# A change to a kernel

A Trainium2 kernel in raw Bass. Each change is traced through the code before it is run; then its result is given, and at the end why.

## The inputs

The reference program's inputs, by name, type and shape:

~~~text
x: float32 [3125, 256]
src: int32 [53125]
dst: int32 [53125]
edge_type_4: int32 [53125]
L0_gnn_W: float32 [256, 256]
L0_gnn_a_l: float32 [1, 4, 64]
L0_gnn_a_r: float32 [1, 4, 64]
L0_ffn_attention_mask: float32 [8, 1, 1, 256]
L0_ffn_wr: float32 [256, 1]
L0_ffn_br: float32 [1]
L0_ffn_w1: float32 [256, 1024]
L0_ffn_b1: float32 [1024]
L0_ffn_w2: float32 [1024, 256]
L0_ffn_b2: float32 [256]
L1_gnn_self_W: float32 [256, 256]
L1_gnn_self_b: float32 [256]
L1_gnn_rel_W: float32 [4, 256, 256]
L1_ffn_router_w: float32 [8, 256]
L1_ffn_w1: float32 [8, 256, 256]
L1_ffn_b1: float32 [8, 256]
L1_ffn_w2: float32 [8, 256, 256]
L1_ffn_b2: float32 [8, 256]
~~~

## The kernel

This version passes the check below. Parts that the changes do not touch are left out, as marked.

~~~python
import itertools
from contextlib import ExitStack
import concourse.bass as bass
from concourse import mybir
ALU = mybir.AluOpType
ACT = mybir.ActivationFunctionType
AX = mybir.AxisListType.X
F32 = mybir.dt.float32
F16 = mybir.dt.float16
BF16 = mybir.dt.bfloat16
I32 = mybir.dt.int32
U16 = mybir.dt.uint16
# ... lines 13 to 16 left out
D = 256
NP = 125
NT = N // NP
# ... lines 20 to 32 left out
GRP = 8
GROUPS = COLS // GRP
TILES_B = (E + NT * 127) // 128
GROUPS_B = (TILES_B + GRP - 1) // GRP
COLS_B = GROUPS_B * GRP
# ... lines 38 to 52 left out
CHUNKS = ((0, 9), (9, 17))
LOAD = 4
AW = 260
U5 = 5
SPANS = ((0, 112), (112, NP))
STORE = 16 * len(SPANS)
SETS = NT // U5
# ... lines 60 to 95 left out
def build(nc, x, src, dst, etype, W, a_l, a_r, wr, br, w1, b1, w2, b2,
          self_W, self_b, rel_W, router, mw1, mb1, mw2, mb2, out):
    ctx = ExitStack()
    sem = lambda name: ctx.enter_context(nc.semaphore(name))
    sems = lambda name, n: [sem(f"{name}_{k}") for k in range(n)]
    ps = ctx.enter_context(nc.psum_tensor("ps", [128, 8, 512], F32))
# ... lines 102 to 109 left out
    ident, ones, before, upto, lower, iota_n = (base.tile(n, [128, 128]) for n in ("ident", "ones", "before", "upto", "lower", "iota_n"))
# ... lines 111 to 113 left out
    xa = base.tile("xa", [NP, NT, D])
# ... lines 115 to 120 left out
    first_root = base.tile("first_root", [1, 1])
    mean, var, tmp25, rstd, nmr = (base.tile(n, [NP, NT]) for n in ("mean", "var", "tmp25", "rstd", "nmr"))
    xs = base.tile("xs", [NP, U5, D])
    xt = base.tile("xt", [128, U5, 2, NP])
# ... lines 125 to 147 left out
    tile_f, pos = ({g: low.tile(f"{n}_{g}", [NP, EC]) for g in "ab"} for n in ("tile_f", "pos"))
# ... lines 149 to 162 left out
    in_tile = {g: m.bitcast(BF16)[:, 0:NT * EC].rearrange("p (q e) -> p q e", e=EC) for g, m in (
        ("a", acc[:, :]), ("b", xa[:, :, :].rearrange("p t d -> p (t d)")))}
# ... lines 165 to 206 left out
    xb = wide[0:NP, :].rearrange("p (t d) -> p t d", d=D)
# ... lines 208 to 217 left out
    s1, s2 = (end.tile(n, [NP, NT]) for n in ("s1", "s2"))
# ... lines 219 to 235 left out
    hot_ec = wide[0:NP, 0:2 * NT * MOE_TILES].bitcast(F16).rearrange("p (k t v c) -> p k t v c", k=2, v=2, c=MOE_TILES)
    w1_flat = w1b[:, :, :].rearrange("p e n -> p (e n)")
    vector_step, scalar_step, pool_step = sem("vector_step"), sem("scalar_step"), sem("pool_step")
    vn, an, pn = Steps(), Steps(), Steps()
    pool_ready = sem("pool_ready")
    CONSTS, ABD, HRL, GMAX, ACC1, ONES1, IOTAS = range(1, 8)
    src_in, dst_in, typ_in, w_in, a_in, x_in = (sem(n) for n in ("src_in", "dst_in", "typ_in", "w_in", "a_in", "x_in"))
    ffn_in, rel_in, moe_in = sem("ffn_in"), sem("rel_in"), sem("moe_in")
    tiles_marked, totals_made, bases_ready = sem("tiles_marked"), sem("totals_made"), sem("bases_ready")
    rank_made, rank_read = sem("rank_made"), sem("rank_read")
    ends_turned, reach_ready, reach_summed = sem("ends_turned"), sem("reach_ready"), sem("reach_summed")
    planned, slots_ready = sem("sorts_planned"), sem("slots_ready")
    var_ready, root_done, norm_ready = sem("var_ready"), sem("root_done"), sem("norm_ready")
    w_turned_p, w_turned_a, wa_made, wa_copied = (sem(n) for n in ("w_turned_p", "w_turned_a", "wa_made", "wa_copied"))
    x_normed, x_turned, xt_copied = sem("x_normed"), sem("x_turned"), sem("xt_copied")
    h_made, h_copied, rows_stored = sem("h_made"), sem("h_copied"), sems("rows_stored", U5)
    rows_hot = {g: sem(f"rows_hot_{g}") for g in "ab"}
    cols_hot = {g: sem(f"cols_hot_{g}") for g in "ab"}
    weighed = {g: sem(f"payloads_weighed_{g}") for g in "ab"}
    moved = {g: sem(f"columns_moved_{g}") for g in "ab"}
    sort_closed = sem("sort_closed")
    slots_cleared, words_ready, words_back = (sem(n) for n in ("slots_cleared", "words_ready", "words_back"))
    parts_ready, gm_ready = sem("hl_parts_ready"), sem("gm_ready")
    s_gath = sems("gathered", RING)
    hot_ready, hot_turned, hot_copied = sem("hot_ready"), sem("hot_turned"), sem("hot_copied")
    picked, pick_summed, scored, exp_done = sem("picked"), sem("pick_summed"), sem("scored"), sem("exp_done")
    rows_weighed = sem("rows_weighed")
    summed = {g: sem(f"pairs_summed_{g}") for g in "ab"}
    added = {g: sem(f"pairs_added_{g}") for g in "ab"}
    acc_normed, x1_made, x_added, dotted = sem("acc_normed"), sem("x1_made"), sem("x_added"), sem("dotted")
    wcol_ready, wcol_turned, wrow_ready, w_stored, wall_in = (
        sem(n) for n in ("wcol_ready", "wcol_turned", "wrow_ready", "w_stored", "wall_in"))
    up_made, gelu_done, down_made, ffn_copied, b2_added, x2_made = (
        sem(n) for n in ("up_made", "gelu_done", "down_made", "ffn_copied", "b2_added", "x2_made"))
    y_made, y_copied = sem("y_made"), sem("y_copied")
# ... lines 271 to 277 stand in the diff
    turned, first_done, second_done, gelu_e, rows_in, staged, y_done = (
        sem(n) for n in ("turned", "first_done", "second_done", "gelu_e", "rows_in", "staged", "y_done"))
    y_put = sems("y_put", MOE_BODY)
    y_in, combined, out_stored = sems("y_in", SETS), sem("combined"), sem("out_stored")
    iota_p = ps[:, 3, 0:128]
    weight_p = lambda g: ps[:, 3, 128 + 32 * g:160 + 32 * g].rearrange("p (s h) -> p s h", h=HEADS)
    ring = lambda k: (k % DEEP) * GRP
    sent_by = lambda slot: len(range(slot, SENT, RING))
    groups_in = lambda slot: len(range(slot // GRP, GROUPS, DEEP))
    sent_b_by = lambda slot: len(range(slot, SENT_B, RING))
    filled = {"a": lambda k, slot: sent_by(slot) + k // DEEP + 1,
              "b": lambda k, slot: sent_by(slot) + groups_in(slot) + sent_b_by(slot) + k // DEEP + 1}
    matrix = lambda m: m.rearrange("(k p) n -> p k n", p=128)
    flat = lambda tile, t: tile[:, t, :]
    acc_cols = lambda t, n: acc[:, t * AW:t * AW + n]
    rows3 = lambda tile: tile.rearrange("p (s h) -> p s h", h=HEADS)
    b8 = lambda tile: tile[:, :].unsqueeze(2).to_broadcast([NP, NT, EXP])
    spread = lambda v, n: v.unsqueeze(len(v.shape)).to_broadcast([*v.shape, n])
    ALL = slice(0, NT)
    set_of = lambda i, n=1: slice(i * U5, (i + n) * U5)
    TURN = {"h": 0, "ffn": NT, "rel": 2 * NT, "self": 3 * NT, "moe": 4 * NT}
    def offsets(engine, table, at, n, top_value):
        return nc.values_load_multi_w_load_instructions(
# ... lines 301 to 306 stand in the diff
        for tile, op, cm in ((ident, ALU.is_equal, -1), (before, ALU.is_gt, -1), (upto, ALU.is_ge, -1), (lower, ALU.is_gt, 1)):
            p.affine_select(tile[:, :], ones[:, :], pattern=[[-cm, 128]], compare_op=op, fill=0.0, base=0, channel_multiplier=cm)
        for tile, n in ((iota_c, COLS), (iota_r, 128), (iota_n, 128)):
            p.iota(tile[:, :], [[1, n]], base=0, channel_multiplier=0, allow_small_or_imprecise_dtypes=True)
        p.iota(row_f[:, :], [[1, 1]], base=0, channel_multiplier=1, allow_small_or_imprecise_dtypes=True)
        p.memset(ones_b[:, :], 1.0)
        p.memset(prefix["a"][:, 0:1], 0.0)
        p.memset(zeros_e[:, :], 0.0).then_inc(pool_ready, 1)
        p.memset(a_bd[:, :, :], 0.0).then_inc(pool_ready, 1)
        p.memset(hrl[:, :, :], -3.0e38).then_inc(pool_ready, 1)
    def setup_sync(s):
        ev = lambda v: v.rearrange("(p c) -> p c", c=EC)
        s.dma_start(keys["a"][:, :], ev(src)).then_inc(src_in, 16)
        s.dma_start(keys["b"][:, :], ev(dst)).then_inc(dst_in, 16)
        for lo, hi in SPANS:
            s.dma_start(xa[lo:hi, :, :], x_rows[lo:hi, :, :]).then_inc(x_in, 16)
        s.dma_start(type_i[:, :], ev(etype)).then_inc(typ_in, 16)
        s.dma_start(w_cat[:, :, 0:D], matrix(W)).then_inc(w_in, 16)
        s.wait_ge(pool_ready, ABD)
        for table, n, dt in ((slot_tab, COLS, F32), (slot_tab_b, COLS_B, I32)):
            slots = table.rearrange("(p c) o -> p (c o)", c=n)
            for half in range(2):
                s.dma_start(slots[:, half * (n // 2):(half + 1) * (n // 2)], zeros_e[:, 0:n].bitcast(dt)).then_inc(slots_cleared, 16)
        for h in range(HEADS):
            for k, a in ((0, a_r), (4, a_l)):
                s.dma_start(a_bd[(h % 2) * HD:(h % 2 + 1) * HD, h // 2, k + h:k + h + 1],
                            a[0, h, :].rearrange("(d o) -> d o", o=1)).then_inc(a_in, 16)
    plan_bank = lambda g, h: ps[:, {"a": 4, "b": 6}[g] + h, :]
    def marks_vector(v):
        v.wait_ge(pool_ready, CONSTS)
        v.tensor_copy(above_b[:, :], before[:, :])
        v.tensor_scalar(mark_b[:, :], ident[:, :], MARK, None, ALU.mult).then_inc(vector_step, vn.up())
        v.wait_ge(vector_step, vn.n)
        v.tensor_tensor(mark_b[:, :], mark_b[:, :], above_b[:, :], ALU.add).then_inc(vector_step, vn.up())
        v.wait_ge(vector_step, vn.n)
# ... lines 342 to 347 left out
    def mark_tiles(v, g, lo, hi):
        for q in range(lo, hi):
            ins = v.tensor_scalar(in_tile[g][:, q, :], tile_f[g][:, :], float(q), None, ALU.is_equal)
        if hi == NT and lo < hi:
# ... lines 352 to 354 left out
        for h, (lo, m) in enumerate(CHAIN_HALVES):
# ... lines 356 to 377 left out
        lo, m = CHAIN_HALVES[half]
# ... lines 379 to 384 left out
    def rank_step(t, g, n, i):
        if i == 0:
            t.wait_ge(bases_ready, n + 1)
            for h, (lo, m) in enumerate(CHAIN_HALVES):
                t.matmul(plan_bank(g, h)[0:NP, 0:NT * m], ones[0:1, 0:NP], bases[g][:, :, lo:lo + m], start=True, stop=False, skip_group_check=True)
        for h, (lo, m) in enumerate(CHAIN_HALVES):
            at = lambda k: in_tile[g][:, :, k * CHAINS + lo:k * CHAINS + lo + m]
            bank = plan_bank(g, h)[0:NP, 0:NT * m]
            if i:
                t.wait_ge(rank_read, 2 * (PSTEPS * n + i - 1) + h + 1)
                t.matmul(bank, unmark_b[0:NP, 0:NP], at(i - 1), start=False, stop=False, skip_group_check=True)
                t.matmul(bank, ones_b[0:NP, 0:NP], at(i - 1), start=False, stop=False, skip_group_check=True)
            t.matmul(bank, mark_b[0:NP, 0:NP], at(i), start=False, stop=(i == PSTEPS - 1), skip_group_check=True).then_inc(rank_made, 1)
    def read_rank(v, g, n, i):
        for h, (lo, m) in enumerate(CHAIN_HALVES):
# ... lines 400 to 437 left out
    def turn_ends(t, g, n):
        t.wait_ge(rank_read, 2 * PSTEPS * (n + 1))
        t.matmul(plan_bank(g, 0)[0:NT, 0:1], ends[:, n, :], ones[0:1, 0:1], start=True, stop=True).then_inc(ends_turned, 1)
    def unit_tiles_tensor(t, g, n):
        t.wait_ge(reach_ready, n + 1)
        t.matmul(plan_bank(g, 0)[0:1, 0:units[g]], ones[0:NT, 0:1], reach[g][:, :], start=True, stop=True).then_inc(reach_summed, 1)
# ... lines 444 to 457 left out
    def norm_sums(v, at):
        v.tensor_tensor(mean[:, at], stats[:, at, 1], stats[:, at, 4], ALU.add)
        v.tensor_tensor(tmp25[:, at], stats[:, at, 1], stats[:, at, 4], ALU.subtract)
        v.tensor_tensor(var[:, at], stats[:, at, 2], stats[:, at, 5], ALU.add).then_inc(vector_step, vn.up())
        v.wait_ge(vector_step, vn.n)
        v.scalar_tensor_tensor(tmp25[:, at], tmp25[:, at], 0.25, tmp25[:, at], ALU.mult, ALU.mult)
        v.tensor_scalar(mean[:, at], mean[:, at], -0.5, None, ALU.mult)
        v.tensor_scalar(var[:, at], var[:, at], 1.0 / D, EPS, ALU.mult, ALU.add).then_inc(vector_step, vn.up())
        v.wait_ge(vector_step, vn.n)
        v.tensor_tensor(var[:, at], var[:, at], tmp25[:, at], ALU.add).then_inc(var_ready, 1)
    def norm_scale(v, n, at):
        v.wait_ge(root_done, n)
        v.reciprocal(rstd[:, at], tmp25[:, at]).then_inc(vector_step, vn.up())
        v.wait_ge(vector_step, vn.n)
        v.tensor_tensor(nmr[:, at], mean[:, at], rstd[:, at], ALU.mult).then_inc(norm_ready, 1)
    def norm_root(a, n, at):
        a.activation(first_root[:, :], ones[0:1, 0:1], ACT.Sqrt)
        a.wait_ge(var_ready, n)
        a.activation(tmp25[:, at], var[:, at], ACT.Sqrt).then_inc(root_done, 1)
    def h_weights_scalar(a):
        a.wait_ge(w_turned_p, 1)
        a.copy(w_t[:, :, :].rearrange("p j (k i) -> p j k i", k=2),
               ps[:, 0, :].rearrange("p (k j i) -> p j k i", k=2, j=2)).then_inc(w_turned_a, 1)
        a.wait_ge(wa_made, 1)
        a.copy(w_cat[:, :, D:D + 8], ps[:, 1, 0:16].rearrange("p (k c) -> p k c", k=2)).then_inc(wa_copied, 1)
    def h_steps_scalar(a):
        a.wait_ge(norm_ready, 1)
        for step in range(H_SLOTS):
            t = step
            if t < NT:
                if t >= U5:
                    a.wait_ge(x_turned, t - U5 + 1)
                a.activation(xs[:, t % U5, :], flat(xa, t), ACT.Identity, bias=nmr[:, t:t + 1], scale=rstd[:, t:t + 1]).then_inc(x_normed, 1)
            t = step - 2
            if 0 <= t < NT:
                a.wait_ge(x_turned, t + 1)
                if t >= U5:
                    a.wait_ge(h_made, t - U5 + 1)
                a.copy(xt[:, t % U5, :, :], ps[:, t % 2, 0:2 * NP].rearrange("p (k n) -> p k n", k=2)).then_inc(xt_copied, 1)
            t = step - 4
            if t >= 0:
# ... lines 499 to 501 left out
                a.copy(hbuf[:, t % U5, :], ps[0:NP, 2 + t % 2, 0:AW])
                if t == 0:
                    a.wait_ge(pool_ready, HRL)
                a.copy(hrl[0:NP, t, :], ps[0:NP, 2 + t % 2, D:264]).then_inc(h_copied, 1)
            yield
    def h_weights_tensor(t_eng):
        t_eng.wait_ge(pool_ready, CONSTS)
        t_eng.wait_ge(w_in, 16)
        for k in range(2):
            for j in range(2):
                ins = t_eng.transpose(ps[:, 0, (2 * k + j) * 128:(2 * k + j + 1) * 128], w_cat[:, k, j * 128:(j + 1) * 128], ident[:, :])
# ... lines 513 to 520 left out
    def h_steps_tensor(t_eng):
        for step in range(H_SLOTS):
            t = step - 1
            if 0 <= t < NT:
                t_eng.wait_ge(x_normed, t + 1)
                if t >= 2:
                    t_eng.wait_ge(xt_copied, t - 1)
                for k in range(2):
                    ins = t_eng.transpose(ps[:, t % 2, k * NP:(k + 1) * NP], xs[:, t % U5, k * 128:(k + 1) * 128], ident[0:NP, 0:NP])
                ins.then_inc(x_turned, 1)
            t = step - 3
            if 0 <= t < NT:
                t_eng.wait_ge(xt_copied, t + 1)
                if t >= 2:
                    t_eng.wait_ge(h_copied, t - 1)
                for k in range(2):
                    ins = t_eng.matmul(ps[0:NP, 2 + t % 2, 0:264], xt[:, t % U5, k, :], w_cat[:, k, :], start=(k == 0), stop=(k == 1))
                ins.then_inc(h_made, 1)
            yield
    def h_sync(s):
        for t in range(NT):
            s.wait_ge(h_copied, t + 1)
            for lo, hi in SPANS:
                s.dma_start(h_tab[t * NP + lo:t * NP + hi, :], hbuf[lo:hi, t % U5, :]).then_inc(rows_stored[t % U5], 16)
    def rows_hot_step(v, g, i, c):
        lo, hi = CHUNKS[c]
        n = hi - lo
# ... lines 548 to 551 left out
        v.tensor_tensor(hot_r[:, lo:hi, :], numbers.unsqueeze(1).to_broadcast([NP, n, 128]),
                        plan[g][:, 0, at:at + n].unsqueeze(2).to_broadcast([NP, n, 128]), ALU.is_equal).then_inc(rows_hot[g], 1)
    def col_hot_step(v, g, i, c, j):
        lo, hi = CHUNKS[c]
# ... lines 556 to 563 left out
        if g == "a" or j == hi - 1:
# ... lines 565 to 580 left out
    def move_step(t, g, i, c):
# ... lines 582 to 584 left out
        for j in range(*CHUNKS[c]):
            if g == "a":
                t.wait_ge(cols_hot[g], i * SORT_N + j + 1)
            for k in range(words[g]):
                ins = t.matmul(ps[:, 6 + k, 0:cols[g]], pay[:, k, j, :], hot_of[g][:, j, 0:cols[g]], start=False, stop=False, skip_group_check=True)
        ins.then_inc(moved[g], 1)
    def open_sort(t, g):
        for k in range(words[g]):
            t.matmul(ps[:, 6 + k, 0:COLS], zeros_e[0:NP, 0:128], iota_c[0:NP, :], start=True, stop=False, skip_group_check=True)
    def close_sort(t, g):
        for k in range(words[g]):
            ins = t.matmul(ps[:, 6 + k, 0:COLS], zeros_e[0:NP, 0:128], iota_c[0:NP, :], start=False, stop=True, skip_group_check=True)
# ... lines 597 to 630 left out
    def send_words(p, lo, hi):
        if lo == 0:
            p.wait_ge(words_ready, 2)
        for c in range(lo, hi):
# ... lines 635 to 671 left out
    def front_vector(v):
# ... lines 673 to 683 left out
        def measure(n):
            for t in itertools.islice(measured, n):
                v.bn_stats(stats[:, t, :], flat(xa, t)).then_inc(vector_step, vn.up())
        for i in range(PSTEPS):
            read_rank(v, "a", 0, i)
            measure(1)
        finish_places(v, "a", 0)
        finish_words(v)
        measure(NT)
        v.wait_ge(vector_step, vn.n)
        norm_sums(v, ALL)
        norm_scale(v, 1, ALL)
        for i in range(A_STEPS):
            for c in range(2):
                for _ in hot_steps(v, "a", i, c):
# ... lines 699 to 734 left out
    def plan_b_vector(v, k):
        if k < MARK_PHASES:
            per = -(-NT // MARK_PHASES)
            if k == 0:
# ... lines 739 to 745 left out
                v.wait_ge(x_normed, NT)
# ... lines 747 to 750 left out
        elif k == RANK_PHASE:
            for _ in range(3):
# ... lines 753 to 790 left out
    def attention_pool(p):
# ... lines 792 to 794 left out
        for u in range(U5):
            p.wait_ge(rows_stored[u], STORE * SETS)
# ... lines 797 to 819 left out
    def attention_vector(v):
# ... lines 821 to 828 left out
        for k in range(GROUPS):
# ... lines 830 to 849 left out
            for _ in range(2):
# ... lines 851 to 859 left out
            for _ in steps:
# ... lines 861 to 870 left out
    def copy_hots(a, k):
        for half in range(2):
            a.wait_ge(hot_turned, 2 * k + half + 1)
            a.copy(hot_t[:, k % 2, half * 4:half * 4 + 4, :], ps[0:NP, half, :].rearrange("p (s e) -> p s e", s=4)).then_inc(hot_copied, 1)
# ... lines 875 to 887 left out
    def turn_hots(t, k):
        t.wait_ge(hot_ready, k + 1)
        for half in range(2):
            if k:
                t.wait_ge(hot_copied, 2 * (k - 1) + half + 1)
            for s in range(4):
                ins = t.transpose(ps[0:NP, half, s * 128:(s + 1) * 128], hot[:, ring(k) + half * 4 + s, :], ident[:, :])
# ... lines 895 to 928 left out
    def ffn_sync(s):
# ... lines 930 to 935 left out
        for i in range(SETS):
            beside()
            for lo, hi in SPANS:
                s.dma_start(xa[lo:hi, set_of(i), :], x_rows[lo:hi, set_of(i), :]).then_inc(x_in, 16)
# ... lines 940 to 955 left out
    sent_ffn = lambda tiles, normed: min(SENT_B, SEND_FIRST + SEND_NORMED * normed + SEND_FFN * tiles)
    def ffn_pool(p):
        send_words(p, 0, SEND_FIRST)
        p.wait_ge(x_in, STORE * (1 + SETS))
        for i in range(1, SETS):
            p.wait_ge(acc_normed, i + 1)
            p.tensor_tensor(xa[:, set_of(i), :], xa[:, set_of(i), :], acc3[:, set_of(i), 0:D], ALU.add).then_inc(x1_made, 1)
        for t in range(NT):
            p.wait_ge(x_normed, TURN["ffn"] + t + 1)
            p.tensor_tensor(flat(xa, t), flat(xa, t), acc_cols(t, D), ALU.add).then_inc(x_added, 1)
            send_words(p, sent_ffn(0, t), sent_ffn(0, t + 1))
        p.wait_ge(ffn_in, FFN_IN)
        for t in range(NT):
# ... lines 969 to 971 left out
            p.tensor_tensor(acc_cols(t, D), acc_cols(t, D), b2_s[:, :], ALU.add).then_inc(b2_added, 1)
    def choose_vector(v):
# ... lines 974 to 976 left out
        for r, (_, low_bit) in enumerate(CHOICE):
# ... lines 978 to 1018 left out
    def choose_tensor(t_eng, place):
# ... lines 1020 to 1023 left out
        if n == 0:
            ins = t_eng.matmul(ps[:, 7, 0:1], ones[0:NP, :], votes[0:NP, :], start=True, stop=True)
        elif n == 1:
            ins = t_eng.transpose(ps[0:NT, 7, 128:128 + NP], level[:, :], ident[0:NP, 0:NP])
        elif n < 2 + len(CHOICE):
            tries = 2 ** CHOICE[n - 2][0]
            ins = t_eng.matmul(ps[:, 7, 254 + n:255 + n], ones[0:tries, :], chosen[0:tries, :], start=True, stop=True)
        else:
            t_eng.matmul(ps[0:NP, 7, 384:384 + NT], before[0:NP, 0:NP], level[:, :], start=True, stop=False)
            ins = t_eng.matmul(ps[0:NP, 7, 384:384 + NT], ones[0:NP, 0:NP], run[:, :], start=False, stop=True)
        ins.then_inc(wcol_turned, 1)
    def ffn_vector(v):
        rest = set_of(1, SETS - 1)
# ... lines 1037 to 1041 left out
        def divide(i):
            rows = acc3[:, set_of(i), 0:D].rearrange("p t (h d) -> p t h d", h=HEADS)
            v.tensor_tensor(rows, rows, dinv[:, set_of(i), :].unsqueeze(3).to_broadcast([NP, U5, HEADS, HD]), ALU.mult).then_inc(acc_normed, 1)
        def measure(tiles):
            for t in tiles:
                ins = v.bn_stats(stats[:, t, :], flat(xa, t))
            ins.then_inc(vector_step, vn.up())
        def dot(t):
            v.wait_ge(x_normed, TURN["ffn"] + t + 1)
            if t:
                v.wait_ge(dotted, t)
            v.scalar_tensor_tensor(junk_d[:, :], acc_cols(t, D), 1.0, wr_s[:, :], ALU.mult, ALU.mult,
                                   accum_out=w_dot[:, t:t + 1]).then_inc(dotted, 1)
        v.wait_ge(added["a"], PAIRS)
        v.wait_ge(x_in, STORE * (1 + SETS))
        inverse(set_of(0))
        divide(0)
        v.wait_ge(acc_normed, 1)
        v.tensor_tensor(xa[:, set_of(0), :], xa[:, set_of(0), :], acc3[:, set_of(0), 0:D], ALU.add).then_inc(vector_step, vn.up())
        v.wait_ge(vector_step, vn.n)
        measure(range(U5))
        v.wait_ge(vector_step, vn.n)
        norm_sums(v, set_of(0))
        inverse(rest)
        norm_scale(v, 2, set_of(0))
        for i in range(1, SETS):
            divide(i)
        for i in range(1, SETS):
            v.wait_ge(x1_made, i)
            measure(range(i * U5, (i + 1) * U5))
        v.wait_ge(vector_step, vn.n)
        norm_sums(v, rest)
        norm_scale(v, 3, rest)
        v.wait_ge(norm_ready, 3)
        def norm(t):
            v.tensor_scalar(acc_cols(t, D), flat(xa, t), rstd[:, t:t + 1], nmr[:, t:t + 1], ALU.mult, ALU.add).then_inc(x_normed, 1)
# ... lines 1078 to 1086 left out
        for i in range(SETS):
            if i == SETS - 1:
                v.wait_ge(vector_step, vn.n)
                norm_sums(v, set_of(0, SETS - 1))
                norm_scale(v, 4, set_of(0, SETS - 1))
                v.wait_ge(norm_ready, 4)
                for t in range(U5):
                    norm_tile(v, t, "rel")
            for step in range(i * U5, (i + 1) * U5 + 1):
                t = step
                if t < (i + 1) * U5:
                    v.wait_ge(b2_added, t + 1)
                    v.scalar_tensor_tensor(flat(xa, t), acc_cols(t, D), gate[:, t:t + 1], flat(xa, t), ALU.mult, ALU.add).then_inc(x2_made, 1)
                t = step - 1
                if t >= i * U5:
                    v.wait_ge(x2_made, t + 1)
                    ins = v.bn_stats(stats[:, t, :], flat(xa, t))
            ins.then_inc(vector_step, vn.up())
        v.wait_ge(vector_step, vn.n)
        norm_sums(v, set_of(SETS - 1))
        norm_scale(v, 5, set_of(SETS - 1))
        v.wait_ge(norm_ready, 5)
    ffn_turn = lambda t: ps[:, 4 + t % 2 if t < U5 else 6, 0:2 * NP]
    def ffn_scalar(a):
        def keep_turned(t):
            a.wait_ge(x_turned, TURN["ffn"] + t + 1)
            a.copy(xn_t[:, :, t * NP:(t + 1) * NP], ffn_turn(t).rearrange("p (k n) -> p k n", k=2)).then_inc(xt_copied, 1)
        norm_root(a, 2, set_of(0))
        a.wait_ge(norm_ready, 2)
        for step in range(U5 + 2):
            t = step
            if t < U5:
                a.activation(acc_cols(t, D), flat(xa, t), ACT.Identity, bias=nmr[:, t:t + 1], scale=rstd[:, t:t + 1]).then_inc(x_normed, 1)
            if step >= 2:
                keep_turned(step - 2)
        a.activation(first_root[:, :], ones[0:1, 0:1], ACT.Gelu_apprx_tanh)
        a.wait_ge(ffn_in, FFN_IN)
        for i in range(SETS):
            for c in range(HC):
                for half, (lo, n) in enumerate(SPLIT):
                    m = 16 * i + 2 * c + half
                    a.wait_ge(up_made, m + 1)
                    a.activation(hid[:, c, lo:lo + n], ps[:, m % 4, 0:n], ACT.Gelu_apprx_tanh, bias=b1_s[:, c:c + 1]).then_inc(gelu_done, 1)
                if i == 0 and c == 5:
                    norm_root(a, 3, set_of(1, SETS - 1))
            for t in range(i * U5, (i + 1) * U5):
                if t == NT - 3:
                    norm_root(a, 4, set_of(0, SETS - 1))
                if t + U5 < NT:
                    keep_turned(t + U5)
                a.wait_ge(down_made, t + 1)
                a.wait_ge(x_added, t + 1)
                a.wait_ge(dotted, t + 1)
                a.copy(acc_cols(t, D), ps[0:NP, 4 + t % 2, 0:D]).then_inc(ffn_copied, 1)
    def turn_tile(t_eng, t, stage):
        t_eng.wait_ge(x_normed, TURN[stage] + t + 1)
        if t >= 2:
            t_eng.wait_ge(xt_copied, TURN[stage] + t - 1)
        for k in range(2):
            ins = t_eng.transpose(ps[:, t % 2, k * NP:(k + 1) * NP], xs[:, t % U5, k * 128:(k + 1) * 128], ident[0:NP, 0:NP])
        ins.then_inc(x_turned, 1)
    def ffn_tensor(t_eng):
        def turn(t):
            t_eng.wait_ge(x_normed, TURN["ffn"] + t + 1)
            if 2 <= t < U5:
                t_eng.wait_ge(xt_copied, TURN["ffn"] + t - 1)
            elif t > U5:
                t_eng.wait_ge(xt_copied, TURN["ffn"] + t)
# ... lines 1155 to 1160 stand in the diff
        for i in range(SETS):
            for c in range(HC):
                for half, (lo, n) in enumerate(SPLIT):
                    m = 16 * i + 2 * c + half
                    if c == 0:
                        t_eng.wait_ge(xt_copied, TURN["ffn"] + i * U5 + (lo + n) // NP)
                    if m >= 4:
                        t_eng.wait_ge(gelu_done, m - 3)
                    for k in range(2):
                        ins = t_eng.matmul(ps[:, m % 4, 0:n], w1_s[:, k, c * 128:(c + 1) * 128],
                                           xn_t[:, k, i * U5 * NP + lo:i * U5 * NP + lo + n], start=(k == 0), stop=(k == 1))
                    ins.then_inc(up_made, 1)
                choose_tensor(t_eng, (i, "up", c))
            for u in range(U5):
                t = i * U5 + u
                if t + U5 < NT:
                    turn(t + U5)
                if t >= 2:
                    t_eng.wait_ge(ffn_copied, t - 1)
                for c in range(HC):
                    if u == 0:
                        t_eng.wait_ge(gelu_done, 16 * i + 2 * c + 1)
                    elif u == 1 and c == HC - 1:
                        t_eng.wait_ge(gelu_done, 16 * i + 16)
                    ins = t_eng.matmul(ps[0:NP, 4 + t % 2, 0:D], hid[:, c, u * NP:(u + 1) * NP], w2_s[:, c, :],
                                       start=(c == 0), stop=(c == HC - 1))
                ins.then_inc(down_made, 1)
                choose_tensor(t_eng, (i, "down", u))
    def norm_tile(v, t, stage):
        if t >= U5:
            v.wait_ge(x_turned, TURN[stage] + t - U5 + 1)
        v.tensor_scalar(xs[:, t % U5, :], flat(xa, t), rstd[:, t:t + 1], nmr[:, t:t + 1], ALU.mult, ALU.add).then_inc(x_normed, 1)
    def table_vector(v):
        for t in range(U5, NT):
            norm_tile(v, t, "rel")
        merge_words(v)
    def table_pool(p):
        p.wait_ge(norm_ready, 5)
# ... lines 1199 to 1201 left out
    def table_tensor(t_eng):
        t_eng.wait_ge(rel_in, 16 * 6)
        for step in range(NT + 1):
# ... lines 1205 to 1208 left out
            if t >= 0:
                b = 2 + 2 * (t % 2)
                t_eng.wait_ge(xt_copied, TURN["rel"] + t + 1)
                if t >= 2:
                    t_eng.wait_ge(y_copied, t - 1)
                for half in range(2):
                    for k in range(2):
                        ins = t_eng.matmul(ps[0:NP, b + half, :], xt[:, t % U5, k, :],
                                           rel_s[:, k, 2 * half:2 * half + 2, :].rearrange("p r d -> p (r d)"), start=(k == 0), stop=(k == 1))
                ins.then_inc(y_made, 1)
    def table_scalar(a):
        for step in range(NT + 1):
            if step == 2:
                norm_root(a, 5, set_of(SETS - 1))
            t = step
            if t < NT:
                a.wait_ge(x_turned, TURN["rel"] + t + 1)
                if t >= U5:
                    a.wait_ge(y_made, t - U5 + 1)
                a.copy(xt[:, t % U5, :, :], ps[:, t % 2, 0:2 * NP].rearrange("p (k n) -> p k n", k=2)).then_inc(xt_copied, 1)
            t = step - 1
            if t >= 0:
                b = 2 + 2 * (t % 2)
                a.wait_ge(y_made, t + 1)
                if t >= U5:
                    a.wait_ge(rows_stored[t % U5], STORE * (SETS + t // U5))
                a.copy(ybuf[:, t % U5, :, :].rearrange("p (a r) d -> p a (r d)", a=2), ps[0:NP, b:b + 2, :]).then_inc(y_copied, 1)
    def table_sync(s):
        y_rows = y_tab.rearrange("(r n) d -> n r d", r=REL)
        for t in range(NT):
            s.wait_ge(y_copied, t + 1)
            for lo, hi in SPANS:
                s.dma_start(y_rows[t * NP + lo:t * NP + hi, :, :], ybuf[lo:hi, t % U5, :, :]).then_inc(rows_stored[t % U5], 16)
            if t == NT - 2:
                words_b_sync(s)
    def relation_sync(s):
        bcast = lambda row, k: row.rearrange("(o d) -> o d", o=1).to_broadcast([k, row.shape[0]])
        for u in range(U5):
            s.wait_ge(rows_stored[u], STORE * 2 * SETS)
# ... lines 1248 to 1256 left out
    def relation_pool(p):
        for u in range(U5):
            p.wait_ge(rows_stored[u], STORE * 2 * SETS)
        p.wait_ge(slots_ready, 3)
        for k in range(GROUPS_B):
            gather_group(p, k, y_tab, D, "b")
    def relation_vector(v):
        v.wait_ge(slots_ready, 3)
        v.wait_ge(pool_ready, ONES1)
        v.wait_ge(rel_in, 16 * 6)
        v.wait_ge(y_copied, NT)
        v.tensor_copy(iota_p, iota_n[:, :]).then_inc(vector_step, vn.up())
        v.wait_ge(vector_step, vn.n)
        for k in range(GROUPS_B):
            one_hots(v, k, "b", rel_hot)
            at = offsets(ENG.DVE, acc_at["b"], GRP * k, GRP, (NT - 1) * AW)
            for j in range(GRP):
                add_unit(v, "b", GRP * k + j, at[j], D + 1)
            if k < NT:
                v.wait_ge(self_made, k + 1)
                v.tensor_tensor(flat(xb, k), ps[0:NP, 1, 0:D], sb_s[:, :], ALU.add).then_inc(self_added, 1)
    def relation_scalar(a):
        a.wait_ge(norm_ready, 5)
        for i in range(NT):
            a.wait_ge(x_turned, TURN["self"] + i)
            a.activation(xs[:, 0, :], flat(xa, i), ACT.Identity, bias=nmr[:, i:i + 1], scale=rstd[:, i:i + 1]).then_inc(x_normed, 1)
            a.wait_ge(x_turned, TURN["self"] + i + 1)
            if i:
                a.wait_ge(self_made, i)
            a.copy(xt[:, 0, :, :], ps[:, 0, 0:2 * NP].rearrange("p (k n) -> p k n", k=2)).then_inc(xt_copied, 1)
    def relation_tensor(t):
        t.wait_ge(pool_ready, ONES1)
        for k in range(GROUPS_B):
            if k < NT:
                t.wait_ge(x_normed, TURN["self"] + k + 1)
                if k:
                    t.wait_ge(xt_copied, TURN["self"] + k)
                for c in range(2):
                    ins = t.transpose(ps[:, 0, c * NP:(c + 1) * NP], xs[:, 0, c * 128:(c + 1) * 128], ident[0:NP, 0:NP])
                ins.then_inc(x_turned, 1)
            t.wait_ge(rel_hot, k + 1)
# ... lines 1298 to 1303 stand in the diff
                    t.wait_ge(self_added, k)
# ... lines 1305 to 1313 stand in the diff
        p.iota(dump[:, :], [[128, MOE_TILES]], base=2 * N + 2, channel_multiplier=1, allow_small_or_imprecise_dtypes=True)
        p.iota(row_id[:, :], [[1, 1]], base=1, channel_multiplier=1, allow_small_or_imprecise_dtypes=True).then_inc(pool_ready, 1)
        for t in range(NT):
# ... lines 1317 to 1354 stand in the diff
            a.wait_ge(er_col, k + 1)
            a.mul(hot_ec[:, k, :, 0, :], hot_raw[:, k, :, :], row_id[:, 0:1]).then_inc(er_row, 1)
    def route_tensor(t_eng):
        t_eng.wait_ge(moe_in, MOE_IN)
        for k in range(2):
# ... lines 1360 to 1369 stand in the diff
                    ins = t_eng.transpose(route_turn(t)[:, k * NP:(k + 1) * NP], acc[:, t * AW + k * 128:t * AW + (k + 1) * 128], ident[0:NP, 0:NP])
                ins.then_inc(x_turned, 1)
            t = step - 2
            if t >= 0:
                t_eng.wait_ge(xt_copied, TURN["moe"] + t + 1)
                for k in range(2):
                    ins = t_eng.matmul(logit_p[:, t, :], xt[:, t % U5, k, :], r_t[:, k, :], start=(k == 0), stop=(k == 1))
                ins.then_inc(logit_made, 1)
        t_eng.wait_ge(routed, 1)
        t_eng.matmul(ps[0:EXP, 4, 0:1], cnt_e[:, :], ones[0:NP, 0:1], start=True, stop=True).then_inc(route_made, 1)
        t_eng.wait_ge(routed, 2)
        t_eng.matmul(ps[0:EXP, 4, 8:9], upto[0:EXP, 0:EXP], tot_e[:, 1:2], start=True, stop=True).then_inc(route_made, 1)
        t_eng.matmul(ps[0:NP, 7, 0:EXP], before[0:NP, 0:NP], cnt_e[:, :], start=True, stop=False)
# ... lines 1383 to 1388 stand in the diff
            for t in range(NT):
                if t % U5 == 0:
                    t_eng.wait_ge(er_hot, k * SETS + t // U5 + 1)
# ... lines 1392 to 1400 stand in the diff
        v.wait_ge(added["b"], COLS_B)
        v.tensor_scalar(s1[:, :], acc3[:, :, D], 1.0, None, ALU.max).then_inc(vector_step, vn.up())
        v.wait_ge(vector_step, vn.n)
# ... lines 1404 to 1424 stand in the diff
        v.tensor_tensor(logit[:, :, :], logit_p, b8(s1), ALU.subtract).then_inc(logit_ready, 1)
        v.wait_ge(prob_exp, 1)
        v.tensor_reduce(s1[:, :], prob[:, :, :], AX, ALU.add).then_inc(vector_step, vn.up())
        v.wait_ge(vector_step, vn.n)
        v.reciprocal(s2[:, :], s1[:, :]).then_inc(vector_step, vn.up())
        v.wait_ge(vector_step, vn.n)
        v.tensor_tensor(prob[:, :, :], prob[:, :, :], b8(s2), ALU.mult).then_inc(vector_step, vn.up())
        v.wait_ge(vector_step, vn.n)
        v.wait_ge(pool_ready, IOTAS)
        for k, left in enumerate((prob, comb)):
            v.tensor_reduce(s1[:, :], left[:, :, :], AX, ALU.max).then_inc(vector_step, vn.up())
            v.wait_ge(vector_step, vn.n)
            v.tensor_tensor(top[:, :, :], left[:, :, :], b8(s1), ALU.is_equal).then_inc(vector_step, vn.up())
            v.wait_ge(vector_step, vn.n)
            v.tensor_tensor(top[:, :, :], top[:, :, :], order[:, :, :], ALU.mult).then_inc(vector_step, vn.up())
            v.wait_ge(vector_step, vn.n)
            v.tensor_reduce(s1[:, :], top[:, :, :], AX, ALU.max).then_inc(vector_step, vn.up())
            v.wait_ge(vector_step, vn.n)
            v.tensor_tensor(top[:, :, :], top[:, :, :], b8(s1), ALU.is_equal).then_inc(vector_step, vn.up())
            v.wait_ge(vector_step, vn.n)
            if k == 0:
                v.scalar_tensor_tensor(comb[:, :, :], top[:, :, :], -2.0, prob[:, :, :], ALU.mult, ALU.add)
                v.tensor_copy(sel[:, :, :], top[:, :, :]).then_inc(vector_step, vn.up())
            else:
                v.tensor_tensor(sel[:, :, :], sel[:, :, :], top[:, :, :], ALU.add).then_inc(vector_step, vn.up())
            v.wait_ge(vector_step, vn.n)
        v.tensor_reduce(cnt_e[:, :], sel[:, :, :].rearrange("p t e -> p e t"), AX, ALU.add).then_inc(routed, 1)
        v.wait_ge(route_made, 1)
        v.tensor_scalar(tot_e[:, 0:1], ps[0:EXP, 4, 0:1], 1.0 / 128, 127 / 2 / 128, ALU.mult, ALU.add).then_inc(vector_step, vn.up())
        v.wait_ge(vector_step, vn.n)
        v.tensor_scalar(tot_e[:, 1:2], tot_e[:, 0:1], BIG, BIG, ALU.add, ALU.subtract).then_inc(vector_step, vn.up())
        v.wait_ge(vector_step, vn.n)
        v.tensor_scalar(starts_e[:, :], before[0:EXP, 0:EXP], tot_e[:, 1:2], 128.0, ALU.mult, ALU.mult).then_inc(routed, 1)
        v.wait_ge(route_made, 2)
        v.tensor_copy(tot_e[:, 2:3], ps[0:EXP, 4, 8:9]).then_inc(vector_step, vn.up())
# ... lines 1460 to 1511 left out
    def route_weights(v):
# ... lines 1513 to 1518 left out
        v.reciprocal(s2[:, :], s1[:, :]).then_inc(vector_step, vn.up())
        v.wait_ge(vector_step, vn.n)
        v.tensor_tensor(comb[:, :, :], comb[:, :, :], b8(s2), ALU.mult)
# ... lines 1522 to 1531 left out
    def moe_pool(p):
        p.wait_ge(moe_ready, 1)
        for u in range(U5):
            p.wait_ge(rows_stored[u], STORE * 3 * SETS)
# ... lines 1536 to 1548 left out
    def moe_gathered(u):
        slot = u % MOE_BODY
        return 16 * (filled["b"](slot // GRP, slot) + len(range(slot // GRP, GROUPS_B, DEEP)) + u // MOE_BODY)
    def moe_tensor(t):
        t.wait_ge(moe_ready, 1)
        for step in range(MOE_TILES + 2):
            u = step
            if u < MOE_TILES:
# ... lines 1557 to 1559 left out
                for k in range(2):
                    ins = t.transpose(ps[:, u % 2, k * 128:(k + 1) * 128], gath[:, u % MOE_BODY, k * 128:(k + 1) * 128], ident[:, :])
# ... lines 1562 to 1587 left out
        for step in range(MOE_TILES + 2):
# ... lines 1589 to 1622 left out
    def combine_loads(eng, sets):
        y_rows = y_nodes[0:2 * N, :].rearrange("(t p k) d -> p t k d", p=NP, k=2)
        eng.wait_ge(turned, MOE_TILES)
        for u in range(MOE_BODY):
            eng.wait_ge(y_put[u], 16 * MOE_TURNS)
        for i in sets:
            for lo, hi in SPANS:
                eng.dma_start(set_rows[i][lo:hi], y_rows[lo:hi, i * U5:(i + 1) * U5, :, :]).then_inc(y_in[i], 16)
    def combine_sync(s):
# ... lines 1632 to 1634 left out
        for i in range(SETS):
            tiles = slice(i * U5, (i + 1) * U5)
            s.wait_ge(combined, 2 * U5 * (i + 1))
            for lo, hi in SPANS:
                s.dma_start(out_rows[lo:hi, tiles, :], xa[lo:hi, tiles, :]).then_inc(out_stored, 16)
        s.wait_ge(out_stored, 16 * 2 * SETS)
    def combine_vector(v):
        v.wait_ge(x_added, 2 * NT)
        for t in range(NT):
            i, u = t // U5, t % U5
            v.wait_ge(y_in[i], 32)
            for k in range(2):
                if k:
                    v.wait_ge(combined, 2 * t + 1)
                v.scalar_tensor_tensor(flat(xa, t), set_rows[i][:, u, k, :], coef[:, k, t:t + 1], flat(xa, t), ALU.mult, ALU.add
# ... lines 1650 to 1652 left out
    with ctx, nc.Block() as block:
        @block.sync
        def _(s):
# ... lines 1656 to 1664 left out
        def _(p):
# ... lines 1666 to 1674 left out
        def _(v):
# ... lines 1676 to 1685 left out
        def _(a):
# ... lines 1687 to 1695 left out
        def _(t):
# ... lines 1697 to 1721 left out
~~~

## The check

Each version is built for the chip and then run in the instruction-level simulator with its race detector on. The run must end, and the outputs must be finite and agree with the reference within bounds. A version can fail by a data race, a semaphore race, a deadlock, NaN or inf, wrong values, a read of memory that it has not written, or a refusal by the build. The simulator fills memory that was never written with NaN and refuses most reads of bytes that still belong to an earlier tile. The race detector takes semaphore waits and drains, with what follows from them, as order. Queue order serves between TensorE's matmuls and transposes, except in the row-tile case below; on another engine it does not order a compute instruction's write after an earlier compute instruction's read, whatever the distance. It also counts as data races, when nothing orders them, two engines on one PSUM bank and 32-partition quadrant, reads included; two matmuls from different row tiles of one tiling mode into one bank and quadrant; and two Pool instructions in which different Q7 cores both read or both write the same 16 partitions, the cores being counted from each operand's start partition. A wait on an engine's compute instruction covers its earlier compute instructions. Most reads of SBUF or PSUM bytes last written under another tensor's name are refused, padding included.

## Change 1, to the kernel above

~~~diff
--- before.py
+++ after.py
@@ -271,7 +271,7 @@
     rel_hot, self_made, self_added = sem("rel_hot"), sem("self_made"), sem("self_added")
     rs_turned, rt_copied = sem("rs_turned"), sem("rt_copied")
     third_summed, third_relu, x3_made = sem("third_summed"), sem("third_relu"), sem("x3_made")
-    logit_made, logit_copied, logit_ready, prob_exp = (sem(n) for n in ("logit_made", "logit_copied", "logit_ready", "prob_exp"))
+    logit_made, late_normed, logit_ready, prob_exp = (sem(n) for n in ("logit_made", "late_normed", "logit_ready", "prob_exp"))
     routed, route_made = sem("routed"), sem("route_made")
     er_col, er_tile, er_row, er_hot, nodes_made = (sem(n) for n in ("er_col", "er_tile", "er_row", "er_hot", "nodes_made"))
     moe_ready = sem("moe_ready")
@@ -301,6 +301,9 @@
             table[0:1, at:at + n], engines=[engine], min_val=0, max_val=top_value,
             skip_runtime_bounds_check_because="the tile or expert is the minimum of a count and the last one")[1]
     x_rows = x.rearrange("(t p) d -> p t d", p=NP)
+    def stay_warm(t, n, bank):
+        for _ in range(n):
+            t.matmul(ps[:, bank, 384:512], ident[:, :], ident[:, :], start=True, stop=True, skip_group_check=True)
     def setup_pool(p):
         p.memset(ones[:, :], 1.0).then_inc(pool_step, pn.up())
         p.wait_ge(pool_step, pn.n)
@@ -1155,6 +1158,7 @@
             for k in range(2):
                 ins = t_eng.transpose(ffn_turn(t)[:, k * NP:(k + 1) * NP], acc[:, t * AW + k * 128:t * AW + (k + 1) * 128], ident[0:NP, 0:NP])
             ins.then_inc(x_turned, 1)
+        stay_warm(t_eng, 20, 7)
         for t in range(U5):
             turn(t)
         t_eng.wait_ge(ffn_in, FFN_IN)
@@ -1298,6 +1302,8 @@
             for j in range(GRP):
                 t.wait_ge(s_gath[ring(k) + j], 16 * filled["b"](k, ring(k) + j))
                 sum_unit(t, "b", k, j, D + 1)
+                if k >= GROUPS_B - 3:
+                    stay_warm(t, 1, 7)
             if k < NT:
                 t.wait_ge(xt_copied, TURN["self"] + k + 1)
                 if k:
@@ -1305,9 +1311,14 @@
                 for c in range(2):
                     ins = t.matmul(ps[0:NP, 1, 0:D], xt[:, 0, c, :], self_s[:, c, :], start=(c == 0), stop=(c == 1))
                 ins.then_inc(self_made, 1)
+    HALVES = (slice(0, 3 * U5), slice(3 * U5, NT))
     route_turn = lambda t: ps[:, (0, 1, 4, 5, 6)[t % U5], 0:2 * NP]
     logit_p = ps[0:NP, 2, 0:NT * EXP].rearrange("p (t e) -> p t e", e=EXP)
-    AHEAD = 3
+    def route_normed(eng, t):
+        if t < HALVES[1].start:
+            eng.wait_ge(x_normed, TURN["moe"] + t + 1)
+        else:
+            eng.wait_ge(late_normed, t - HALVES[1].start + 1)
     def route_pool(p):
         p.iota(order[:, :, :], [[0, NT], [-1, EXP]], base=EXP, channel_multiplier=0, allow_small_or_imprecise_dtypes=True)
         p.iota(tile_id[:, :, :], [[KTH, 2], [1, NT]], base=0, channel_multiplier=0, allow_small_or_imprecise_dtypes=True)
@@ -1317,38 +1328,36 @@
             p.wait_ge(third_relu, t + 1)
             p.tensor_tensor(flat(xa, t), flat(xa, t), flat(xb, t), ALU.add).then_inc(x3_made, 1)
         for t in range(NT):
-            p.wait_ge(x_normed, TURN["moe"] + t + 1)
+            route_normed(p, t)
             p.tensor_tensor(flat(xa, t), flat(xa, t), acc_cols(t, D), ALU.add).then_inc(x_added, 1)
         p.wait_ge(er_col, 2)
         p.tensor_tensor(hot_ec[:, 1, :, 1, :], hot_raw[:, 1, :, :], spread(tile_id[:, 1, :], MOE_TILES), ALU.mult).then_inc(er_tile, 1)
     def route_scalar(a):
         a.wait_ge(rs_turned, 1)
         a.copy(r_t[:, :, :], ps[:, 0, 0:2 * EXP].rearrange("p (k e) -> p k e", k=2)).then_inc(rt_copied, 1)
-        def relu(i):
-            for t in range(i * U5, (i + 1) * U5):
-                a.wait_ge(third_summed, t + 1)
-                a.activation(flat(xb, t), flat(xb, t), ACT.Relu).then_inc(third_relu, 1)
-        def normed(i):
-            a.wait_ge(var_ready, 6 + i)
-            a.activation(tmp25[:, set_of(i)], var[:, set_of(i)], ACT.Sqrt).then_inc(root_done, 1)
-            a.wait_ge(norm_ready, 6 + i)
-            for t in range(i * U5, (i + 1) * U5):
-                a.wait_ge(x3_made, t + 1)
+        def root(h):
+            a.wait_ge(var_ready, 6 + h)
+            a.activation(tmp25[:, HALVES[h]], var[:, HALVES[h]], ACT.Sqrt).then_inc(root_done, 1)
+        def keep_turned(t):
+            a.wait_ge(x_turned, TURN["moe"] + t + 1)
+            if t >= U5:
+                a.wait_ge(logit_made, t - U5 + 1)
+            a.copy(xt[:, t % U5, :, :], route_turn(t).rearrange("p (k n) -> p k n", k=2)).then_inc(xt_copied, 1)
+        a.activation(first_root[:, :], ones[0:1, 0:1], ACT.Sqrt)
+        for t in range(NT):
+            a.wait_ge(third_summed, t + 1)
+            a.activation(flat(xb, t), flat(xb, t), ACT.Relu).then_inc(third_relu, 1)
+        root(0)
+        a.wait_ge(norm_ready, 6)
+        for step in range(NT + 2):
+            t = step
+            if t < HALVES[1].start:
                 a.activation(acc_cols(t, D), flat(xa, t), ACT.Identity, bias=nmr[:, t:t + 1], scale=rstd[:, t:t + 1]).then_inc(x_normed, 1)
-        def keep_turned(i):
-            for t in range(i * U5, (i + 1) * U5):
-                a.wait_ge(x_turned, TURN["moe"] + t + 1)
-                if t >= U5:
-                    a.wait_ge(logit_made, t - U5 + 1)
-                a.copy(xt[:, t % U5, :, :], route_turn(t).rearrange("p (k n) -> p k n", k=2)).then_inc(xt_copied, 1)
-        a.activation(first_root[:, :], ones[0:1, 0:1], ACT.Sqrt)
-        for i in range(AHEAD):
-            relu(i)
-        for i in range(SETS):
-            normed(i)
-            if i + AHEAD < SETS:
-                relu(i + AHEAD)
-            keep_turned(i)
+            if step == U5:
+                root(1)
+            t = step - 2
+            if t >= 0:
+                keep_turned(t)
         a.wait_ge(logit_ready, 1)
         a.activation(prob[:, :, :], logit[:, :, :], ACT.Exp).then_inc(prob_exp, 1)
         for k in range(2):
@@ -1360,10 +1369,13 @@
             ins = t_eng.transpose(ps[:, 0, k * EXP:(k + 1) * EXP], r_s[:, k * 128:(k + 1) * 128], ident[0:EXP, 0:EXP])
         ins.then_inc(rs_turned, 1)
         t_eng.wait_ge(rt_copied, 1)
+        for t in range(8, 23):
+            t_eng.wait_ge(x3_made, t + 1)
+            stay_warm(t_eng, 3, 7)
         for step in range(NT + 2):
             t = step
             if t < NT:
-                t_eng.wait_ge(x_normed, TURN["moe"] + t + 1)
+                route_normed(t_eng, t)
                 if t >= U5:
                     t_eng.wait_ge(xt_copied, TURN["moe"] + t - U5 + 1)
                 for k in range(2):
@@ -1383,6 +1395,7 @@
         t_eng.matmul(ps[0:NP, 7, 0:EXP], ones[0:EXP, 0:NP], starts_e[:, :], start=False, stop=True).then_inc(route_made, 1)
         t_eng.wait_ge(routed, 3)
         t_eng.matmul(ps[0:1, 4, 0:MOE_TILES], ones[0:EXP, 0:1], reach_e[:, :], start=True, stop=True).then_inc(route_made, 1)
+        stay_warm(t_eng, 24, 5)
         t_eng.wait_ge(er_tile, 2)
         for k in range(2):
             t_eng.wait_ge(er_row, k + 1)
@@ -1392,9 +1405,10 @@
                 ins = t_eng.matmul(ps[:, 6, 0:2 * MOE_TILES], hot_er[:, k * NT + t, :], hot_ec[:, k, t, :, :].rearrange("p v c -> p (v c)"),
                                    start=(k == 0 and t == 0), stop=(k == 1 and t == NT - 1))
         ins.then_inc(nodes_made, 1)
+        stay_warm(t_eng, 14, 7)
     def route_sync(s):
         for t in range(NT):
-            s.wait_ge(x_normed, TURN["moe"] + t + 1)
+            route_normed(s, t)
             for lo, hi in SPANS:
                 s.dma_start(xn_tab[t * NP + lo:t * NP + hi, :], acc[lo:hi, t * AW:t * AW + D]).then_inc(rows_stored[t % U5], 16)
     def route_vector(v):
@@ -1404,21 +1418,26 @@
         v.reciprocal(s2[:, :], s1[:, :]).then_inc(vector_step, vn.up())
         v.wait_ge(vector_step, vn.n)
         v.wait_ge(self_added, NT)
-        def third(i):
-            for t in range(i * U5, (i + 1) * U5):
-                v.scalar_tensor_tensor(flat(xb, t), acc_cols(t, D), s2[:, t:t + 1], flat(xb, t), ALU.mult, ALU.add).then_inc(third_summed, 1)
-        for i in range(AHEAD):
-            third(i)
-        for i in range(SETS):
-            for t in range(i * U5, (i + 1) * U5):
+        def measure(lo, hi):
+            for t in range(lo, hi):
                 v.wait_ge(x3_made, t + 1)
                 ins = v.bn_stats(stats[:, t, :], flat(xa, t))
             ins.then_inc(vector_step, vn.up())
-            v.wait_ge(vector_step, vn.n)
-            norm_sums(v, set_of(i))
-            if i + AHEAD < SETS:
-                third(i + AHEAD)
-            norm_scale(v, 6 + i, set_of(i))
+        for t in range(NT):
+            v.scalar_tensor_tensor(flat(xb, t), acc_cols(t, D), s2[:, t:t + 1], flat(xb, t), ALU.mult, ALU.add).then_inc(third_summed, 1)
+        split = HALVES[1].start
+        measure(0, split)
+        v.wait_ge(vector_step, vn.n)
+        norm_sums(v, HALVES[0])
+        measure(split, split + 2)
+        norm_scale(v, 6, HALVES[0])
+        measure(split + 2, NT)
+        v.wait_ge(vector_step, vn.n)
+        norm_sums(v, HALVES[1])
+        norm_scale(v, 7, HALVES[1])
+        v.wait_ge(norm_ready, 7)
+        for t in range(split, NT):
+            v.tensor_scalar(acc_cols(t, D), flat(xa, t), rstd[:, t:t + 1], nmr[:, t:t + 1], ALU.mult, ALU.add).then_inc(late_normed, 1)
         v.wait_ge(logit_made, NT)
         v.tensor_reduce(s1[:, :], logit_p, AX, ALU.max).then_inc(vector_step, vn.up())
         v.wait_ge(vector_step, vn.n)
~~~

### Trace

1. The hunks, in diff order.
 - `logit_copied` becomes `late_normed`.
 - `stay_warm(t, n, bank)` is added: `n` fp32 matmuls of `ident` by `ident` into `ps[:, bank, 384:512]`, all partitions, start and stop set, no increment.
 - `ffn_tensor`: 20 of them on bank 7 before the first turns.
 - `relation_tensor`: one on bank 7 after each unit in the last three groups.
 - `HALVES` (0:15 and 15:NT) and `route_normed` are added; `AHEAD` goes.
 - Pool, sync and TensorE use `route_normed` in place of `x_normed`.
 - `route_scalar`: all ReLUs, then `root(0)`, 15 normalisations, `root(1)` at step 5, and `xt` copies two steps behind.
 - `route_tensor`: 3 matmuls on bank 7 per `x3_made` for t = 8..22, then 24 on bank 5, then 14 on bank 7.
 - `route_vector`: all thirds, statistics in two parts, and late tiles written to `acc` with `late_normed`.

2. `stay_warm` legality. The output is 128 fp32 columns in one bank, ending at 512, so it stays in the bank. The operands are [128, 128] fp32 SBUF, K = M = 128. `ident` is written in `setup_pool`, and TensorE waits `pool_ready` CONSTS in `h_weights_tensor` long before. `moe_tensor` still uses `ident[:, :]`, so the tile remains live. The name `late_normed` has no printed clash, and no printed line uses `logit_copied`.

3. `ffn_tensor` on bank 7. Is an accumulation or a read still open there? Sort "b" uses `ps[:, 6 + k, ...]`, possibly bank 7, and `plan_bank("b", 1)` is bank 7. TensorE writes follow each other in queue order. The copy out of bank 7 by another engine is the concern: `stay_warm` has no wait in front of it in this function. The following `turn(0)` waits `x_normed`, but later. TensorE therefore relies on waits inside attention. The lines that read the sorted words and the tail of `attention_tensor` are left out. The copies likely belong to attention or earlier. If they precede a VectorE add that a later unit sum waits for, they are covered, since a wait covers earlier instructions of that engine. This remains the least closed access.

4. Effect on the choice sums. `choose_tensor` writes 0:1, 128:253, 254+n and 384:384+NT of bank 7. All 20 matmuls are issued before `for t in range(U5): turn(t)`, so before every choice matmul. The choice group at 384 opens with start=True and cannot inherit their data. The TensorE to TensorE order is the queue's.

5. `relation_tensor` on bank 7. Printed users in that phase are bank 0 (turn), bank 1 (`ps[0:NP, 1, 0:D]`) and bank 3 (`iota_p`). Does `sum_unit(t, "b", ...)` use bank 7? Its body is left out. If it did, VectorE's `add_unit` could be reading bank 7 beside the new write. During attention bank 7 belonged to sort "b", so units "a" cannot have lived there then; the unit banks of "b" are not shown. Earlier readers of bank 7, the choice reads, finish on VectorE before `x_normed` of "self", because `relation_scalar` starts from `norm_ready` 5.

6. Semaphore counts. `norm_sums` increments `var_ready` once per call: 1 in front, 2 to 5 in `ffn_vector`, now 6 and 7. `root(0)` waits 6 and `root(1)` waits 7. `norm_scale(v, 6)` and `norm_scale(v, 7)` wait `root_done` 6 and 7, and `norm_ready` reaches 6 and 7. `x_normed` in this stage gives 4NT+1 to 4NT+15, all from ScalarE. For t = 15 `route_normed` waits `late_normed` 1, for t = NT-1 it waits NT-15. These match the VectorE loop `range(split, NT)`. Each semaphore has a single source here.

7. Is there a cycle? VectorE issues all thirds with no wait. ScalarE runs every ReLU before `root(0)`, so Pool's x3 loop can finish. VectorE measures 0..14, raises `var_ready` 6, then measures 15 and 16, which need only Pool. `root(0)` waits 6 only. ScalarE steps 0 to 4 normalise tiles 0..4 and copy turns 0, 1, 2; TensorE supplies those after its `x3_made` waits up to 23. At step 5, `root(1)` needs `var_ready` 7, which needs x3 of all tiles and `root_done` 6, both already independent of ScalarE's later work. At step 15 no activation is issued; `keep_turned(13)` needs `x_turned` 14. For the last step `keep_turned(NT-1)` needs `late_normed`, which VectorE gives after `norm_ready` 7. TensorE at t = 5 waits for `xt_copied` 1, given at step 2. ScalarE at t = 5 waits for `logit_made` 1, issued at TensorE step 2. No cycle.

8. The removed `a.wait_ge(x3_made, t + 1)`. Who orders ScalarE's read of `flat(xa, t)` after Pool's write? VectorE waited `x3_made` up to 17 before it could raise `norm_ready` 6, and ScalarE waits that value. Tiles 0..14 are covered.

9. Statistics buffers. `norm_sums(v, HALVES[0])` reads `stats` 0..14 after `v.wait_ge(vector_step, vn.n)`. `measure(15, 17)` writes other columns. The step value it adds is included in the later waits. `root(0)` writes `tmp25` 0..14 after `var_ready`, whose instruction is VectorE's last use; half 1 touches columns 15 up. ScalarE reads `rstd` and `nmr` 0..14 while `norm_scale(v, 7)` writes 15 up: disjoint bytes. Old readers of `nmr` in `relation_scalar` are ordered through `x_normed`, `self_made` and `self_added` NT.

10. Late tiles. VectorE writes `acc_cols(t, D)` for t ≥ 15, and its own third read those bytes. The Trainium skill's VectorE page says a same-engine read after a write is not safe in general without a wait, and the check does not take queue order for a write after an earlier read either. Here `x3_made` t+1 follows `third_relu`, which follows `third_summed` t+1, so the write follows the read's completion. `rstd` and `nmr` are its own recent writes: `v.wait_ge(norm_ready, 7)` closes them, and the `vector_step` wait in `norm_scale` closes `rstd`. The xa input is [125, 256] SBUF with [P, 1] pointer scalars, as in `norm_tile`.

11. Consumers of the late tiles. Pool overwrites xa after `late_normed`, which covers VectorE's statistics and normalising reads. For early tiles `x_normed` carries `norm_ready` 6, which carries the statistics of 0..14. The DMA and the transposes wait the same value before reading `acc`.

12. Warm matmuls in `route_tensor`. The first ones, on bank 7, follow `x3_made` 9, which follows `third_summed`, which follows VectorE's `added["b"]` COLS_B wait: every relation add is complete, whichever bank it read. The 24 on bank 5 follow `xt_copied` for all NT turns, so ScalarE's reads of `route_turn` bank 5 are done; VectorE meanwhile reads bank 7 and bank 4. The PSUM page's warning concerns one bank and quadrant, and these are different banks. The choice of 5 rather than 7 there avoids the unread starts in `ps[0:NP, 7, 0:EXP]`.

13. The final 14 on bank 7. VectorE must have read the starts to form the placement one-hots. TensorE has waited `er_hot`, `er_row` and `er_tile` for both k. The lines raising `er_hot` are left out, but it marks one-hots that need the positions. `nodes_made` is attached to the matmul before the 14, whose bank is 6, so the VectorE read of bank 6 does not meet them.

14. Weighing. The printed two-half normalisation closes in counts, order and liveness. The riskiest new accesses are the unguarded bank 7 writes at the head of `ffn_tensor` and in `relation_tensor`; both rest on unprinted lines, and no printed line contradicts them. The riskiest printed access, VectorE's write of late `acc` tiles, is closed by `v.wait_ge(x3_made, t + 1)` and `v.wait_ge(norm_ready, 7)`. The forecast is a pass, with a PSUM bank race as the leading alternative.

Verdict before the run: it passes the check (chance of passing: 73 in 100).

### Result

The version passed the check. It also gave the right result on a Trainium2 chip.

## Why change 1 passed

A near version failed with a data race:

~~~text
PsumBankConflict: PSUM bank conflict (core 0): DVE READ(ps) and the earlier PE WRITE(ps) both use PSUM bank 7, partitions 0-31, and nothing orders them: the earlier instruction is PE instruction #3993 and engine DVE is only synchronized with PE instructions through #3983.
Prior Instruction I-27368 :  PE Matmult out=[dt.float32@ps_set+3968:[[4096, 128], [1, 128]]] in=[dt.float32@ident_49_set:[[128, 128], [1, 128]], dt.float32@ident_49_set:[[128, 128], [1, 128]]] start_tensor_calc=True stop_tensor_calc=True tile_size=(128, 128) tile_position=(0, 0) 
[cut]
~~~

From that version to this one:

~~~diff
--- before.py
+++ after.py
@@ -1396,5 +1396,5 @@
         t_eng.wait_ge(routed, 3)
         t_eng.matmul(ps[0:1, 4, 0:MOE_TILES], ones[0:EXP, 0:1], reach_e[:, :], start=True, stop=True).then_inc(route_made, 1)
-        stay_warm(t_eng, 24, 7)
+        stay_warm(t_eng, 24, 5)
         t_eng.wait_ge(er_tile, 2)
         for k in range(2):
~~~

The place that could most easily have broken is `stay_warm(t_eng, 24, 5)`. It stands before `t_eng.wait_ge(er_tile, 2)`. Just before it, TensorE has written the expert starts into `ps[0:NP, 7, 0:EXP]`. The VectorE code that reads them is left out, and at this point no printed wait of TensorE covers that read.

The near version had `stay_warm(t_eng, 24, 7)` there. Its message names a TensorE write at `ps_set+3968`, which is 7 * 512 + 384, the column where `stay_warm` starts in bank 7. VectorE was synchronized only through PE #3983, and the write is #3993. The DVE read is likely that of the starts. Its columns need not overlap 384:512, because the check counts one bank and quadrant, as the PSUM page also does.

Bank 5 is free by then. Its last printed users are the turned tiles of `route_turn`. ScalarE's copies of them are covered by `t_eng.wait_ge(xt_copied, TURN["moe"] + t + 1)`, which reaches t = NT - 1 before the logits end. VectorE's printed PSUM reads in `route_vector` are in banks 2 and 4; its read of the starts in bank 7 is left out.

The last `stay_warm(t_eng, 14, 7)` may return to bank 7 because it comes after the `er_tile`, `er_row` and `er_hot` waits. That these follow the read of the starts is likely; the lines are left out.

The trace in hindsight. The forecast was right. Step 12 decided it: it tied the 24 matmuls to bank 5, closed ScalarE's copies with `xt_copied`, and said that 5 rather than 7 avoids the starts, which the near version's message bears out. Step 14 ranked other accesses as riskier and left this one out.



Steps 3, 5 and 13 rested on left-out lines: the readers of the sorted words, the body of `sum_unit`, and the increments of `er_hot`. The pass settles for the checker that the 20 matmuls in `ffn_tensor`, those in `relation_tensor` and the final 14 meet no unordered access to bank 7. The chip run gave the right result; it does not by itself prove the order.

To carry over. To be checked when filler matmuls are added, for each call: which other engine may still be reading or writing any column of that bank and quadrant. Find the TensorE wait before the call that covers the access, or the other engine's wait that puts its access after the filler; a TensorE wait placed after the filler does not protect it.
